# A change to a kernel

A Trainium2 kernel in raw Bass. Each change is traced through the code before it is run; then its result is given, and at the end why.

## The inputs

From the reference program:

~~~python
kernel_name = 'mk_seq_postln_d2_jaxref_r8_37ae21'
~~~

The reference program's inputs, by name, type and shape:

~~~text
L0_attn_x: float32 [4, 1024, 128]
L0_attn_t: float32 [512, 128]
L0_ffn_w_shared_in: float32 [128, 256]
L0_ffn_w_shared_out: float32 [128, 128]
L0_ffn_w1_shared: float32 [128, 256]
L0_ffn_w2: float32 [8, 128, 128]
L0_ffn_w_gate: float32 [128, 8]
L0_ffn_gate_bias: float32 [8]
L1_attn_phazor: float32 [128, 2]
L1_attn_phazor_init: float32 [128, 2]
L1_attn_last_conv_re: float32 [128]
L1_attn_last_conv_im: float32 [128]
L1_ffn_w_shared_in: float32 [128, 256]
L1_ffn_w_shared_out: float32 [128, 128]
L1_ffn_w1_shared: float32 [128, 256]
L1_ffn_w2: float32 [8, 128, 128]
L1_ffn_w_gate: float32 [128, 8]
L1_ffn_gate_bias: float32 [8]
~~~

## The kernel

This version passes the check below. Parts that the changes do not touch are left out, as marked.

~~~python
import numpy as np
import concourse.bass as bass
from concourse import mybir
from contextlib import ExitStack
F32 = mybir.dt.float32
ALU = mybir.AluOpType
ACT = mybir.ActivationFunctionType
AX = mybir.AxisListType
ADD, SUB, MUL = ALU.add, ALU.subtract, ALU.mult
P = 128
BATCH, TIME = 4, 1024
TAPS = 512
CHUNKS = TIME // P
WIDE = BATCH * P
HALF = WIDE // 2
GROUP = 512
TILES = GROUP // P
EXPERTS = 8
EPS = 1e-5
FFT = 1536
BLOCKS = 6
ORDER = [1, 5, 3, 2, 4, 0]
ROOT = float(np.sqrt(3.0) / 2)
ROOT_P = float(1.0 / np.sqrt(P))
GROUPS = 2 * BATCH
UNITS = 2 * GROUPS
ROUTES = 2 * BATCH
NT = 2 * TILES
LOGITS = NT * EXPERTS
DOUBLINGS = 10
SMALL_TABLES = 3
# ... lines 32 to 75 left out
         "k0", "k6"]
INV = ["a", "rm", "cc", "sm", "aR", "t2", "r", "g", "v", "uu", "p", "m", "gv", "s", "um",
       "e", "o", "ep", "t1", "q", "y3", "y0", "y6", "f", "qr", "qm", "w", "y1", "y5", "y7", "y2", "y4"]
U_READY = {1: "V1", 5: "V5", 3: "V3", 2: "re2", 4: "re4", 0: "k6"}
# ... lines 80 to 96 stand in the diff
CH_TURN = {key: i for i, key in enumerate(channel_turns())}
def build(nc, d, out):
    ctx = ExitStack()
    with ctx:
        def sb(name, shape, dt=F32):
            return ctx.enter_context(nc.sbuf_tensor(name, shape, dt))
        def sem(name):
            return ctx.enter_context(nc.semaphore(name))
# ... lines 105 to 109 left out
        third = sb("third", [P, 8704])
        def blocks(ap, n, size):
            return [ap[:, i * size:(i + 1) * size] for i in range(n)]
# ... lines 113 to 117 left out
        fwd = third[:, 0:3072].rearrange("p (k i c) -> p k i c", k=BLOCKS, i=4)
# ... lines 119 to 124 left out
        wbc = [first[:, i * 4096:(i + 1) * 4096].rearrange("p (e c) -> p e c", e=EXPERTS) for i in range(2)]
        sil = blocks(first[:, 8192:9216], 2, GROUP)
        h_shared = blocks(first[:, 9216:10240], 2, GROUP)
        x2T = blocks(second[:, 0:2048], 4, GROUP)
        x2tok = blocks(second[:, 2048:5120], 6, GROUP)
        drive = [blocks(second[:, 5120 + i * 1024:6144 + i * 1024], 2, GROUP) for i in range(2)]
        state = [second[:, 7168 + i * 1024:8192 + i * 1024] for i in range(2)]
# ... lines 132 to 139 stand in the diff
        rank = sb("rank", [P, NT, EXPERTS])
        w_sin = [sb(f"w_sin{l}", [P, 2 * P]) for l in range(2)]
        w_rin = [sb(f"w_rin{l}", [P, 2 * P]) for l in range(2)]
        w_out = [sb(f"w_out{l}", [P, 1 + EXPERTS, P]) for l in range(2)]
        w_gate = [sb(f"w_gate{l}", [P, EXPERTS]) for l in range(2)]
        bias = [sb(f"bias{l}", [P, EXPERTS]) for l in range(2)]
        w_mean = [sb(f"w_mean{l}", [P, 1 + EXPERTS]) for l in range(2)]
        xT = [sb(f"xT{k}", [P, GROUP]) for k in range(GROUPS)]
# ... lines 148 to 160 left out
        euler = sb("euler", [P, 1])
        phazor, phazor_init, last = sb("phazor", [P, 2]), sb("phazor_init", [P, 2]), sb("last", [P, 2])
        col = sb("col", [P, 16])
        powers = sb("powers", [P, DOUBLINGS, 4])
# ... lines 165 to 175 stand in the diff
        gates = nc.dram_tensor("gates", (ROUTES, 2 * EXPERTS * TILES, P), F32).ap()
        x_loaded = [[sem(f"x_loaded{h}_{n}") for n in range(CHUNKS)] for h in range(2)]
        t_loaded, param_loaded = sem("t_loaded"), sem("param_loaded")
        fwd_loaded = [sem(f"fwd_loaded{i}") for i in range(3)]
# ... lines 180 to 185 stand in the diff
        dve_inv = [sem(f"dve_inv{h}") for h in range(2)]
        pool_col, pool_tab, act_tab = sem("pool_col"), sem("pool_tab"), sem("act_tab")
        dve_ln1, pool_ln1, normed1 = sem("dve_ln1"), sem("pool_ln1"), sem("normed1")
        mean_found, centred = sem("mean_found"), sem("centred")
        ch_ready, ch_copied = sem("ch_ready"), sem("ch_copied")
        logits_done, dve_gate, exp_done = sem("logits_done"), sem("dve_gate"), sem("exp_done")
        gate_turned, gate_copied = sem("gate_turned"), sem("gate_copied")
        gate_written = [sem(f"gate_written{i}") for i in range(2)]
        spread_done = [sem(f"spread_done{i}") for i in range(2)]
        gate_done, up_done, silu_done, h_done = (sem(n) for n in ("gate_done", "up_done", "silu_done", "h_done"))
        scaled, y_ready, summed, tok_ready = sem("scaled"), sem("y_ready"), sem("summed"), sem("tok_ready")
        squared, pool_ve, pool_rs, normed = sem("squared"), sem("pool_ve"), sem("pool_rs"), sem("normed")
        driven, scanned, turned, subbed = sem("driven"), sem("scanned"), sem("turned"), sem("subbed")
        z_ready, z_added = sem("z_ready"), sem("z_added")
        squared3, pool_ve3, pool_rs3, normed3 = sem("squared3"), sem("pool_ve3"), sem("pool_rs3"), sem("normed3")
        stored = [sem(f"stored{i}") for i in range(4)]
        x_dram = d["L0_attn_x"].rearrange("b (n p) c -> p n b c", p=P)
        out_dram = out.rearrange("b (g n p) c -> p b g n c", p=P, g=2)
# ... lines 204 to 213 stand in the diff
            sp.dma_start(t_in, d["L0_attn_t"].rearrange("(n p) c -> p n c", p=P)).then_inc(t_loaded, 16)
            for half in range(2):
# ... lines 216 to 224 stand in the diff
                sp.dma_start(w_sin[l][:], d[name + "w_shared_in"]).then_inc(weights_loaded[l], 16)
                sp.dma_start(w_rin[l][:], d[name + "w1_shared"]).then_inc(weights_loaded[l], 16)
                sp.dma_start(w_out[l][:, 0], d[name + "w_shared_out"]).then_inc(weights_loaded[l], 16)
                sp.dma_start(w_out[l][:, 1:], d[name + "w2"].rearrange("e h c -> h e c")).then_inc(weights_loaded[l], 16)
                sp.dma_start(w_gate[l][:], d[name + "w_gate"]).then_inc(weights_loaded[l], 16)
                sp.dma_start(bias[l][:], d[name + "gate_bias"].partition_broadcast(P)).then_inc(weights_loaded[l], 16)
            def write_gates(r):
                sp.wait_ge(gate_copied, r + 1)
                sp.dma_start(gates[r], gateT[r % 2][:]).then_inc(gate_written[r % 2], 16)
            def spread_gates(n):
                r, g = n // 2, n % 2
                if g == 0:
                    sp.wait_ge(gate_written[r % 2], 16 * (r // 2 + 1))
                if n >= 2:
                    sp.wait_ge(scaled, EXPERTS * (n - 1))
                rows = gates[r, g * EXPERTS * TILES:(g + 1) * EXPERTS * TILES].rearrange("a c -> (a c)")
                sp.dma_start(wbc[n % 2].rearrange("p e c -> p (e c)"), rows.partition_broadcast(P)).then_inc(
                    spread_done[n % 2], 16)
            def store(n):
# ... lines 244 to 254 stand in the diff
            for i in range(4):
                sp.wait_ge(stored[i], 16 * 2)
        @block.tensor
        def _(pe):
            mm = nc.tensor.matmul
            def filter_block(i):
                k = ORDER[i]
                if i >= 2:
                    pe.wait_ge(t_kept, 2 * (i - 1))
                for o in range(2):
                    for q in range(2):
                        last_ = mm(t_ps[i % 2][:, o * P:(o + 1) * P], fwd[:, k, 2 * o + q, :], t_u[:, k, q, :],
# ... lines 267 to 273 stand in the diff
                    pe.wait_ge(products, 2 * (6 * half + i + 1))
                else:
                    pe.wait_ge(z_kept, 2 * (6 * half + i + 1))
            def transform_block(turn):
                kind, half, i = TURNS[turn]
                k = ORDER[i]
                bank_free(turn)
                if kind == "f":
                    pe.wait_ge(fwd_step[half], after(FWD, U_READY[k]))
                    matrix, source, done = fwd, u[half][k], x_block
                else:
                    pe.wait_ge(spectra, 2 * (6 * half + i + 1))
# ... lines 286 to 292 stand in the diff
                turn = CH_TURN[(norm, k)]
                if norm == 1:
                    pe.wait_ge(normed1, k + 1)
                    rows = tok1[k % 2]
                elif norm == 2:
                    pe.wait_ge(normed, k + 1)
                    rows = x2tok[k % 6]
                else:
                    pe.wait_ge(normed3, k + 1)
                    rows = x3tok[k % 2]
                if turn:
                    pe.wait_ge(ch_copied, turn)
                for t in range(TILES):
                    last_ = nc.tensor.transpose(to_ch[:, t * P:(t + 1) * P], rows[:, t * P:(t + 1) * P], ident[:])
                last_.then_inc(ch_ready, 1)
            def tokens(n):
# ... lines 309 to 311 left out
                for t in range(TILES):
                    last_ = nc.tensor.transpose(to_tok[:, t * P:(t + 1) * P], ySB[n % 2][:, t * P:(t + 1) * P], ident[:])
                last_.then_inc(tok_ready, 1)
            def tokens3(m):
# ... lines 316 to 323 stand in the diff
                last_.then_inc(z_ready, 1)
            def logits(r):
                l = r // BATCH
                pe.wait_ge(ch_copied, x_turn(2 * r + 1))
                if r:
                    pe.wait_ge(gate_copied, r)
                for t in range(NT):
                    x = xT[2 * (r % BATCH) + t // TILES]
                    last_ = mm(route_ps[:, t * EXPERTS:(t + 1) * EXPERTS], x[:, (t % TILES) * P:(t % TILES + 1) * P],
                               w_gate[l][:], start=True, stop=True)
                last_.then_inc(logits_done, 1)
# ... lines 335 to 361 stand in the diff
                    pe.wait_ge(scaled, EXPERTS * n + e + 1)
                    last_ = mm(y_ps[:], w_out[l][:, 1 + e], hs[(EXPERTS * n + e) % 16], start=False,
                               stop=(e == EXPERTS - 1))
                    if e == EXPERTS - 1:
                        last_.then_inc(y_ready, 1)
# ... lines 367 to 418 stand in the diff
            tokens(UNITS - 1)
# ... lines 420 to 430 stand in the diff
            act.dma_start(rank[:], d["rank"]).then_inc(const_loaded, 16)
            def keep_filter(i):
                k = ORDER[i]
                act.wait_ge(t_block, i + 1)
                run(t_spec[:, k, 0:2], t_ps[i % 2][:, 0:2 * P].rearrange("p (a c) -> p a c", a=2), ACT.Copy).then_inc(t_kept, 1)
                run(t_spec[:, k, 2], t_ps[i % 2][:, 0:P], ACT.Copy).then_inc(t_kept, 1)
            def keep_inverse(turn):
# ... lines 438 to 444 stand in the diff
                    run(junk[:, e], w_out[l][:, e], ACT.Copy, scale=-1.0 / P, accum_out=w_mean[l][:, e:e + 1]).then_inc(mean_found, 1)
                for e in range(1 + EXPERTS):
                    act.wait_ge(mean_found, l * (1 + EXPERTS) + e + 1)
                    run(w_out[l][:, e], w_out[l][:, e], ACT.Identity, bias=w_mean[l][:, e:e + 1]).then_inc(centred, 1)
            def normalise1(k):
                b, g = k // 2, k % 2
                act.wait_ge(pool_ln1, (b + 1) * 3)
                if k >= 2:
                    act.wait_ge(ch_ready, CH_TURN[(1, k - 2)] + 1)
                for t in range(TILES):
                    chunk = g * TILES + t
                    last_ = run(tok1[k % 2][:, t * P:(t + 1) * P], y_all[:, chunk, b, :], ACT.Identity,
                                bias=sh1[:, b, chunk:chunk + 1], scale=rs1[:, b, chunk:chunk + 1])
                last_.then_inc(normed1, 1)
            def copy_channels(norm, k):
                turn = CH_TURN[(norm, k)]
                act.wait_ge(ch_ready, turn + 1)
                if norm == 2:
                    if k >= 4:
# ... lines 464 to 469 stand in the diff
                act.wait_ge(gate_done, 2 * n + kind + 1)
                if n:
                    act.wait_ge(h_done, 2 * n + kind - 1)
                run(sil[kind], gate_ps[:], ACT.Silu).then_inc(silu_done, 1)
            def exponentials(r):
                act.wait_ge(dve_gate, r * GATE_STEPS + 3)
                run(expo[:], shifted[:], ACT.Exp).then_inc(exp_done, 1)
            def copy_gates(r):
                act.wait_ge(gate_turned, r + 1)
                if r >= 2:
                    act.wait_ge(gate_written[r % 2], 16 * (r // 2))
                run(gateT[r % 2][:], r_gateT, ACT.Copy).then_inc(gate_copied, 1)
# ... lines 482 to 485 left out
            def squares(n):
# ... lines 487 to 495 left out
                for t in range(TILES):
                    last_ = run(rows[:, t * P:(t + 1) * P], to_tok[:, t * P:(t + 1) * P], ACT.Square, scale=ROOT_P,
                                accum_out=ssq[n % 2][:, t:t + 1])
                last_.then_inc(squared, 1)
            def normalise(n):
                act.wait_ge(pool_rs, n + 1)
                rows = token_rows(n)
                for t in range(TILES):
                    last_ = run(rows[:, t * P:(t + 1) * P], to_tok[:, t * P:(t + 1) * P], ACT.Copy,
                                scale=rs[n % 2][:, t:t + 1])
                last_.then_inc(normed, 1)
            def squares3(m):
                act.wait_ge(z_added, m + 1)
                if m >= 2:
                    act.wait_ge(pool_ve3, m - 1)
                    act.wait_ge(ch_ready, CH_TURN[(3, m - 2)] + 1)
                for t in range(TILES):
                    last_ = run(x3tok[m % 2][:, t * P:(t + 1) * P], to_tok3[:, t * P:(t + 1) * P], ACT.Square,
                                scale=ROOT_P, accum_out=ssq3[m % 2][:, t:t + 1])
                last_.then_inc(squared3, 1)
            def normalise3(m):
                act.wait_ge(pool_rs3, m + 1)
                for t in range(TILES):
# ... lines 519 to 596 stand in the diff
            normalise(UNITS - 1)
# ... lines 598 to 603 stand in the diff
            nc.gpsimd.memset(euler[:], float(np.e)).then_inc(set_up, 1)
            nc.gpsimd.memset(cosT[:, 0:1], 1.0).then_inc(pool_tab, 1)
            nc.gpsimd.memset(sinT[:, 0:1], 0.0).then_inc(pool_tab, 1)
            zr, zi = powers[:, :, 0], powers[:, :, 1]
            def decay():
                pool.wait_ge(param_loaded, 16 * 4)
# ... lines 610 to 630 left out
            def small_table(j):
                n, re, im = 1 << j, zr[:, j:j + 1], zi[:, j:j + 1]
                done = 2 + 4 * (DOUBLINGS - 1) + 6 * j
# ... lines 634 to 641 left out
            def first_state():
                re, im = zr[:, 0:1], zi[:, 0:1]
                tt(col[:, 8:9], last[:, 1:2], im, MUL).then_inc(pool_col, 1)
                tt(col[:, 9:10], last[:, 1:2], re, MUL).then_inc(pool_col, 1)
                tt(col[:, 12:13], last[:, 0:1], re, MUL).then_inc(pool_col, 1)
                tt(col[:, 13:14], last[:, 0:1], im, MUL).then_inc(pool_col, 1)
# ... lines 648 to 663 stand in the diff
                p0, p1 = prod[turn % 2]
                tt(spec[half][k][0], p0[:, 0:HALF], p0[:, HALF:2 * HALF], SUB).then_inc(spectra, 1)
                tt(spec[half][k][1], p1[:, 0:HALF], p1[:, HALF:2 * HALF], ADD).then_inc(spectra, 1)
# ... lines 667 to 686 left out
                tt(rs3[m % 2][:], ve3[m % 2][:], half_neg[:, 0:TILES], ALU.pow).then_inc(pool_rs3, 1)
            def drive_state(m):
                lo, hi = m % 2 * GROUP, (m % 2 + 1) * GROUP
# ... lines 690 to 695 stand in the diff
                lo, hi = m % 2 * GROUP, (m % 2 + 1) * GROUP
                pool.wait_ge(scanned, 2 * m + 2)
                tt(drive[0][m % 2], state[0][:, lo:hi], cosT[:, lo:hi], MUL).then_inc(turned, 1)
                tt(drive[1][m % 2], state[1][:, lo:hi], sinT[:, lo:hi], MUL).then_inc(turned, 1)
                pool.wait_ge(turned, 2 * m + 2)
                if m >= 2:
                    pool.wait_ge(z_ready, m - 1)
                tt(zT[m % 2], drive[0][m % 2], drive[1][m % 2], SUB).then_inc(subbed, 1)
# ... lines 704 to 716 stand in the diff
                    root3(n - 3)
                if 0 <= n - 2 < GROUPS:
                    turn_state(n - 2)
            decay()
            for j in range(4):
                square_power(j)
            for i in range(BLOCKS):
                product_sums(0, i)
# ... lines 725 to 733 stand in the diff
                small_table(j)
            first_state()
            scale_shift1(2)
            scale_shift1(3)
            for n in range(UNITS):
# ... lines 739 to 741 left out
        def _(dve):
            tt, ts_, stt = nc.vector.tensor_tensor, nc.vector.tensor_scalar, nc.vector.scalar_tensor_tensor
# ... lines 744 to 825 left out
            def keep_filter0():
                i = BLOCKS - 1
                dve.wait_ge(t_block, i + 1)
                dve.wait_ge(const_loaded, 16 * 4)
                tr, ti = t_ps[i % 2][:, 0:P], t_ps[i % 2][:, P:2 * P]
                nc.vector.tensor_copy(t_spec[:, 0, 0, :], tr).then_inc(dve_t0, 1)
                ts_(t_spec[:, 0, 1, :], ti, bin0[:, 1:2], None, MUL).then_inc(dve_t0, 1)
                ts_(t_spec[:, 0, 2, :], ti, bin0[:, 0:1], None, MUL).then_inc(dve_t0, 1)
                dve.wait_ge(dve_t0, 3)
                stt(t_spec[:, 0, 2, :], tr, bin0[:, 1:2], t_spec[:, 0, 2, :], MUL, ADD).then_inc(dve_t0, 1)
# ... lines 836 to 842 stand in the diff
                if turn >= 2:
                    dve.wait_ge(spectra, 2 * (turn - 1))
                x = bank[:].rearrange("p (o b c) -> p o b c", o=2, b=2)
                for which in range(2):
                    t = t_spec[:, k, which:which + 2, :].unsqueeze(2).to_broadcast([P, 2, 2, P])
                    tt(prod[turn % 2][which].rearrange("p (o b c) -> p o b c", o=2, b=2), x, t, MUL).then_inc(products, 1)
            def inverse_transform(half, part):
# ... lines 850 to 923 left out
            def set_rank():
                dve.wait_ge(const_loaded, 16 * 4)
                nc.vector.tensor_copy(r_rank, rank[:]).then_inc(rank_set, 1)
# ... lines 927 to 969 left out
            def hidden(n):
                dve.wait_ge(up_done, 2 * n + 1)
                dve.wait_ge(silu_done, 2 * n + 1)
# ... lines 973 to 984 stand in the diff
                    dve.wait_ge(tok_ready, n - 1)
                tt(ySB[n % 2], y_ps[:], xT[n % GROUPS][:], ADD).then_inc(summed, 1)
            def add_tokens(m):
                dve.wait_ge(z_ready, m + 1)
                tt(to_tok3[:], to_tok3[:], x2tok[m % 6], ADD).then_inc(z_added, 1)
            def scan(m):
                lo, hi = m % 2 * GROUP, (m % 2 + 1) * GROUP
                dve.wait_ge(pool_col, 13)
                for part in range(2):
                    dve.wait_ge(driven, 2 * m + part + 1)
                    if m >= 2:
                        dve.wait_ge(turned, 2 * m - 3 + part)
                    if m % 2:
                        dve.wait_ge(scanned, 2 * m - 1 + part)
# ... lines 999 to 1045 stand in the diff
INPUTS = ["L0_attn_x", "L0_attn_t", "L0_ffn_w_shared_in", "L0_ffn_w_shared_out", "L0_ffn_w1_shared", "L0_ffn_w2",
          "L0_ffn_w_gate", "L0_ffn_gate_bias", "L1_attn_phazor", "L1_attn_phazor_init", "L1_attn_last_conv_re",
          "L1_attn_last_conv_im", "L1_ffn_w_shared_in", "L1_ffn_w_shared_out", "L1_ffn_w1_shared", "L1_ffn_w2",
          "L1_ffn_w_gate", "L1_ffn_gate_bias"]
# ... lines 1050 to 1062 left out
~~~

## The check

Each version is built for the chip and then run in the instruction-level simulator with its race detector on. The run must end, and the outputs must be finite and agree with the reference within bounds. A version can fail by a data race, a semaphore race, a deadlock, NaN or inf, wrong values, a read of memory that it has not written, or a refusal by the build. The simulator fills memory that was never written with NaN and refuses most reads of bytes that still belong to an earlier tile. The race detector takes semaphore waits and drains, with what follows from them, as order. Queue order serves between TensorE's matmuls and transposes, except in the row-tile case below; on another engine it does not order a compute instruction's write after an earlier compute instruction's read, whatever the distance. It also counts as data races, when nothing orders them, two engines on one PSUM bank and 32-partition quadrant, reads included; two matmuls from different row tiles of one tiling mode into one bank and quadrant; and two Pool instructions in which different Q7 cores both read or both write the same 16 partitions, the cores being counted from each operand's start partition. A wait on an engine's compute instruction covers its earlier compute instructions. Most reads of SBUF or PSUM bytes last written under another tensor's name are refused, padding included.

## Change 1, to the kernel above

~~~diff
--- before.py
+++ after.py
@@ -80,17 +80,16 @@
 GATE_STEPS = 17
 def after(steps, name):
     return steps.index(name) + 1
-TURNS = ([("f", 0, i) for i in range(6)] + [("f", 1, i) for i in range(2)] + [("i", 0, i) for i in range(6)]
-         + [("f", 1, i) for i in range(2, 6)] + [("i", 1, i) for i in range(6)])
-ROUTE_SLOT = {2: 2, 4: 3, 5: 4, 7: 5, 9: 6, 11: 7}
-TURN_SLOT = {1: (4, 5), 2: (6, 7)}
+TURNS = [(kind, half, i) for half in range(2) for kind in "fi" for i in range(BLOCKS)]
+ROUTE_SLOT = {1: 2, 2: 3, 5: 4, 7: 5, 9: 6, 11: 7}
+TURN_SLOT = {0: (4, 5), 1: (6, 7)}
 def channel_turns():
     order = [(1, 0), (1, 1), (1, 2), (1, 3)]
     for n in range(UNITS):
+        if 0 <= n - 2 < GROUPS:
+            order.append((2, n - 2))
         if 0 <= n - 4 < GROUPS:
             order.append((3, n - 4))
-        if 0 <= n - 2 < GROUPS:
-            order.append((2, n - 2))
         for k in TURN_SLOT.get(n, ()):
             order.append((1, k))
     return order
@@ -132,8 +131,7 @@
         zT = blocks(second[:, 9216:10240], 2, GROUP)
         x3tok = blocks(second[:, 10240:11264], 2, GROUP)
         ySB = blocks(second[:, 11264:12288], 2, GROUP)
-        tab_tmp = state[0]
-        hs = blocks(third[:, 0:8192], 16, GROUP)
+        hs = blocks(third[:, 0:3072], 6, GROUP) + blocks(third[:, 6144:8192], 4, GROUP) + blocks(third[:, 3072:6144], 6, GROUP)
         bin0 = sb("bin0", [P, 2])
         ident = sb("ident", [P, P])
         centre = sb("centre", [P, P])
@@ -165,11 +163,10 @@
         small_tmp = sb("small_tmp", [P, 16])
         cosT, sinT, in_re, in_im = (sb(n, [P, TIME]) for n in ("cosT", "sinT", "in_re", "in_im"))
         ps = [ctx.enter_context(nc.psum_tensor(f"ps{i}", [P, GROUP], F32)) for i in range(8)]
-        turn_ps = ps[0:3]
+        turn_ps = [ps[turn % 3 + 3 * half] for half in range(2) for turn in range(12)]
         t_ps = [ps[4], ps[5]]
         gate_ps, shared_ps, y_ps, to_tok, to_tok3, to_ch, route_ps = ps[0], ps[1], ps[3], ps[4], ps[5], ps[6], ps[7]
-        def routed_ps(n):
-            return ps[5] if n == 1 else ps[2]
+        routed_ps, h_first = ps[2], xT[GROUPS - 1]
         r_logit, r_key, r_rank, r_rest = (route_ps[:, i * LOGITS:(i + 1) * LOGITS].rearrange("p (a e) -> p a e", a=NT)
                                           for i in range(4))
         r_gateT = route_ps[0:2 * EXPERTS * TILES, 256:256 + P]
@@ -180,6 +177,7 @@
         inv_loaded, const_loaded = sem("inv_loaded"), sem("const_loaded")
         weights_loaded = [sem(f"weights_loaded{l}") for l in range(2)]
         set_up, rank_set = sem("set_up"), sem("rank_set")
+        dve_tab = sem("dve_tab")
         dve_t, fwd_step = sem("dve_t"), [sem(f"fwd_step{h}") for h in range(2)]
         t_block, x_block, t_kept, dve_t0 = sem("t_block"), sem("x_block"), sem("t_kept"), sem("dve_t0")
         products, spectra, z_block, z_kept = sem("products"), sem("spectra"), sem("z_block"), sem("z_kept")
@@ -204,10 +202,8 @@
         def x_turn(n):
             return CH_TURN[(1, n) if n < GROUPS else (3, n - GROUPS)] + 1
         LN1_STEPS = NT + 5
-        def table_steps(j):
-            if j <= SMALL_TABLES:
-                return 2 + 4 * (DOUBLINGS - 1) + 6 * SMALL_TABLES
-            return table_steps(SMALL_TABLES) + 2 * (j - SMALL_TABLES)
+        SMALL_STEPS = 2 + 4 * (DOUBLINGS - 1) + 6 * SMALL_TABLES
+        TABLE_STEPS = 2 * (DOUBLINGS - SMALL_TABLES) + 2
         block = ctx.enter_context(nc.Block())
         @block.sync
         def _(sp):
@@ -216,9 +212,6 @@
                 b = 2 * half
                 for n in (0, 6, 2, 4, 1, 5, 3, 7):
                     sp.dma_start(y_all[:, n, b:b + 2], x_dram[:, n, b:b + 2]).then_inc(x_loaded[half][n], 16)
-                if half == 0:
-                    sp.dma_start(fwd[:, 2:4], d["fwd"][:, 2:4]).then_inc(fwd_loaded[1], 16)
-                    sp.dma_start(fwd[:, 0:5:4], d["fwd"][:, 0:5:4]).then_inc(fwd_loaded[2], 16)
             sp.dma_start(inv, d["inv"]).then_inc(inv_loaded, 16)
             for l in range(2):
                 name = f"L{l}_ffn_"
@@ -244,11 +237,18 @@
                 sp.wait_ge(normed, n + 1)
                 b, g = (n - GROUPS) // 2, n % 2
                 sp.dma_start(out_dram[:, b, g], out_tok[:, n % 4]).then_inc(stored[n % 4], 16)
-            for n in range(-2, UNITS):
-                if n + 2 < UNITS:
-                    if n % 2 == 0:
-                        write_gates((n + 2) // 2)
-                    spread_gates(n + 2)
+            write_gates(0)
+            spread_gates(0)
+            spread_gates(1)
+            write_gates(1)
+            spread = 2
+            for n in range(UNITS):
+                if n - 1 in ROUTE_SLOT:
+                    write_gates(ROUTE_SLOT[n - 1])
+                written = 2 * sum(k < n for k in ROUTE_SLOT) + 4
+                while spread < min(n + 4, written):
+                    spread_gates(spread)
+                    spread += 1
                 if n - 1 >= GROUPS:
                     store(n - 1)
             store(UNITS - 1)
@@ -267,7 +267,10 @@
                                    start=(q == 0), stop=(q == 1))
                 last_.then_inc(t_block, 1)
             def bank_free(turn):
-                if turn < 3:
+                if turn % 12 < 3:
+                    if turn >= 12:
+                        pe.wait_ge(t_kept, 2 * (BLOCKS - 1))
+                        pe.wait_ge(dve_t0, 4)
                     return
                 kind, half, i = TURNS[turn - 3]
                 if kind == "f":
@@ -286,7 +289,7 @@
                     matrix, source, done = inv, spec[half][k], z_block
                 for o in range(2):
                     for q in range(2):
-                        last_ = mm(turn_ps[turn % 3][:, o * HALF:(o + 1) * HALF], matrix[:, k, 2 * o + q, :], source[q],
+                        last_ = mm(turn_ps[turn][:, o * HALF:(o + 1) * HALF], matrix[:, k, 2 * o + q, :], source[q],
                                    start=(q == 0), stop=(q == 1))
                 last_.then_inc(done, 1)
             def channels(norm, k):
@@ -316,8 +319,6 @@
                 pe.wait_ge(subbed, m + 1)
                 if m:
                     pe.wait_ge(normed3, m)
-                else:
-                    pe.wait_ge(scaled, EXPERTS * 2)
                 for t in range(TILES):
                     last_ = mm(to_tok3[:, t * P:(t + 1) * P], zT[m % 2][:, t * P:(t + 1) * P], centre[:],
                                start=True, stop=True)
@@ -335,27 +336,33 @@
             def turn_gates(r):
                 pe.wait_ge(dve_gate, (r + 1) * GATE_STEPS)
                 nc.tensor.transpose(r_gateT, gate[:].rearrange("p g e t -> p (g e t)"), ident[:]).then_inc(gate_turned, 1)
-            def hidden(n):
+            def hidden_shared(n):
                 l, x = n // GROUPS, xT[n % GROUPS]
                 pe.wait_ge(ch_copied, x_turn(n))
                 if n == 0:
-                    pe.wait_ge(z_kept, 24)
+                    pe.wait_ge(z_kept, 12)
                 else:
                     pe.wait_ge(silu_done, 2 * n)
                 mm(gate_ps[:], w_sin[l][:, 0:P], x[:], start=True, stop=True).then_inc(gate_done, 1)
                 if n:
                     pe.wait_ge(h_done, 2 * n - 1)
                 mm(shared_ps[:], w_sin[l][:, P:2 * P], x[:], start=True, stop=True).then_inc(up_done, 1)
+            def hidden_routed(n):
+                l, x = n // GROUPS, xT[n % GROUPS]
                 pe.wait_ge(silu_done, 2 * n + 1)
                 mm(gate_ps[:], w_rin[l][:, 0:P], x[:], start=True, stop=True).then_inc(gate_done, 1)
+                if n == 1:
+                    pe.wait_ge(h_done, 2)
                 if n >= 2:
-                    pe.wait_ge(scaled, EXPERTS * (1 if n == 2 else n))
-                mm(routed_ps(n)[:], w_rin[l][:, P:2 * P], x[:], start=True, stop=True).then_inc(up_done, 1)
+                    pe.wait_ge(scaled, EXPERTS * n)
+                mm(routed_ps[:], w_rin[l][:, P:2 * P], x[:], start=True, stop=True).then_inc(up_done, 1)
             def experts(n, between):
                 l = n // GROUPS
                 pe.wait_ge(centred, (l + 1) * (1 + EXPERTS))
                 if n:
                     pe.wait_ge(summed, n)
+                else:
+                    pe.wait_ge(z_kept, 24)
                 pe.wait_ge(h_done, 2 * n + 1)
                 mm(y_ps[:], w_out[l][:, 0], h_shared[n % 2], start=True, stop=False)
                 for e in range(EXPERTS):
@@ -367,52 +374,62 @@
                     if e in between:
                         between[e]()
             def slot(n):
-                if 0 <= n - 4 < GROUPS:
-                    channels(3, n - 4)
-                if n + 1 < UNITS:
-                    hidden(n + 1)
+                if 2 <= n + 1 < UNITS:
+                    hidden_shared(n + 1)
                 if n:
                     tokens(n - 1)
                 if 0 <= n - 2 < GROUPS:
                     channels(2, n - 2)
+                if 2 <= n + 1 < UNITS:
+                    hidden_routed(n + 1)
+                if n - 1 in ROUTE_SLOT:
+                    turn_gates(ROUTE_SLOT[n - 1])
+                between = {}
+                if 0 <= n - 4 < GROUPS:
+                    between[1] = lambda: channels(3, n - 4)
+                if 0 <= n - 3 < GROUPS:
+                    between[3] = lambda: tokens3(n - 3)
                 if n in ROUTE_SLOT:
-                    logits(ROUTE_SLOT[n])
-                between = {}
-                if 0 <= n - 3 < GROUPS:
-                    between[1] = lambda: tokens3(n - 3)
+                    between[4] = lambda: logits(ROUTE_SLOT[n])
                 if n in TURN_SLOT:
-                    between[3] = lambda: channels(1, TURN_SLOT[n][0])
-                    between[5] = lambda: channels(1, TURN_SLOT[n][1])
+                    between[5] = lambda: channels(1, TURN_SLOT[n][0])
+                    between[6] = lambda: channels(1, TURN_SLOT[n][1])
                 experts(n, between)
-                if n in ROUTE_SLOT:
-                    turn_gates(ROUTE_SLOT[n])
-                if n == 0:
-                    turn_gates(1)
             pe.wait_ge(dve_t, len(T_DVE))
-            for i in range(BLOCKS):
+            for i in range(4):
                 pe.wait_ge(fwd_loaded[i // 2], 16)
                 filter_block(i)
-                transform_block(i)
-            for turn in range(6, 8):
+            transform_block(0)
+            pe.wait_ge(fwd_loaded[2], 16)
+            filter_block(4)
+            transform_block(1)
+            filter_block(5)
+            for turn in range(2, 6):
                 transform_block(turn)
             pe.wait_ge(inv_loaded, 16)
-            for turn in range(8, 18):
+            for turn in range(6, 16):
                 transform_block(turn)
             pe.wait_ge(const_loaded, 16 * 4)
             channels(1, 0)
             channels(1, 1)
             pe.wait_ge(weights_loaded[0], 16 * 6)
             logits(0)
-            for turn in range(18, 20):
-                transform_block(turn)
+            transform_block(16)
+            transform_block(17)
+            hidden_shared(0)
+            turn_gates(0)
+            hidden_routed(0)
+            transform_block(18)
+            transform_block(19)
             channels(1, 2)
+            channels(1, 3)
             transform_block(20)
-            turn_gates(0)
-            channels(1, 3)
+            logits(1)
             for turn in range(21, 24):
                 transform_block(turn)
-            hidden(0)
-            logits(1)
+            hidden_shared(1)
+            hidden_routed(1)
+            turn_gates(1)
             pe.wait_ge(weights_loaded[1], 16 * 6)
             for n in range(UNITS):
                 slot(n)
@@ -420,11 +437,9 @@
         @block.scalar
         def _(act):
             run = nc.scalar.activation
-            act.dma_start(phazor[:], d["L1_attn_phazor"]).then_inc(param_loaded, 16)
-            act.dma_start(phazor_init[:], d["L1_attn_phazor_init"]).then_inc(param_loaded, 16)
-            act.dma_start(last[:, 0:1], d["L1_attn_last_conv_re"].rearrange("(p o) -> p o", o=1)).then_inc(param_loaded, 16)
-            act.dma_start(last[:, 1:2], d["L1_attn_last_conv_im"].rearrange("(p o) -> p o", o=1)).then_inc(param_loaded, 16)
             act.dma_start(fwd[:, 1:6:4], d["fwd"][:, 1:6:4]).then_inc(fwd_loaded[0], 16)
+            act.dma_start(fwd[:, 2:4], d["fwd"][:, 2:4]).then_inc(fwd_loaded[1], 16)
+            act.dma_start(fwd[:, 0:5:4], d["fwd"][:, 0:5:4]).then_inc(fwd_loaded[2], 16)
             act.dma_start(bin0[:], d["bin0"]).then_inc(const_loaded, 16)
             act.dma_start(ident[:], d["ident"]).then_inc(const_loaded, 16)
             act.dma_start(centre[:], d["centre"]).then_inc(const_loaded, 16)
@@ -438,7 +453,7 @@
                 _, half, i = TURNS[turn]
                 act.wait_ge(z_block, 6 * half + i + 1)
                 for o in range(2):
-                    run(u[half][ORDER[i]][o], turn_ps[turn % 3][:, o * HALF:(o + 1) * HALF], ACT.Copy).then_inc(z_kept, 1)
+                    run(u[half][ORDER[i]][o], turn_ps[turn][:, o * HALF:(o + 1) * HALF], ACT.Copy).then_inc(z_kept, 1)
             def centre_weights(l):
                 act.wait_ge(weights_loaded[l], 16 * 6)
                 for e in range(1 + EXPERTS):
@@ -464,6 +479,8 @@
                         act.wait_ge(driven, 2 * (k - 3))
                     target = x2T[k % 4]
                 else:
+                    if norm == 1 and k == GROUPS - 1:
+                        act.wait_ge(scaled, EXPERTS)
                     target = xT[k][:]
                 run(target, to_ch[:], ACT.Copy).then_inc(ch_copied, 1)
             def silu(n, kind):
@@ -519,78 +536,81 @@
                     last_ = run(x3tok[m % 2][:, t * P:(t + 1) * P], to_tok3[:, t * P:(t + 1) * P], ACT.Copy,
                                 scale=rs3[m % 2][:, t:t + 1])
                 last_.then_inc(normed3, 1)
-            def double_tables(j):
-                n, re, im = 1 << j, powers[:, j, 0:1], powers[:, j, 1:2]
-                act.wait_ge(pool_tab, table_steps(j))
-                run(cosT[:, n:2 * n], cosT[:, 0:n], ACT.Copy, scale=re).then_inc(act_tab, 1)
-                run(tab_tmp[:, 0:n], sinT[:, 0:n], ACT.Copy, scale=im).then_inc(act_tab, 1)
+            def table_products(j):
+                n, im = 1 << j, powers[:, j, 1:2]
+                act.wait_ge(pool_tab, SMALL_STEPS)
+                if j > SMALL_TABLES:
+                    act.wait_ge(dve_tab, 2 * (j - SMALL_TABLES))
+                run(cosT[:, n:2 * n], sinT[:, 0:n], ACT.Copy, scale=im).then_inc(act_tab, 1)
                 run(sinT[:, n:2 * n], cosT[:, 0:n], ACT.Copy, scale=im).then_inc(act_tab, 1)
-                run(tab_tmp[:, 512:512 + n], sinT[:, 0:n], ACT.Copy, scale=re).then_inc(act_tab, 1)
-            def input_factors():
-                re, im = phazor_init[:, 0:1], phazor_init[:, 1:2]
-                act.wait_ge(pool_tab, table_steps(DOUBLINGS))
-                run(in_re[:], cosT[:], ACT.Copy, scale=re).then_inc(act_tab, 1)
-                run(state[0], sinT[:], ACT.Copy, scale=im).then_inc(act_tab, 1)
-                run(in_im[:], cosT[:], ACT.Copy, scale=im).then_inc(act_tab, 1)
-                run(state[1], sinT[:], ACT.Copy, scale=re).then_inc(act_tab, 1)
+            def factor_products():
+                act.wait_ge(dve_tab, TABLE_STEPS - 2)
+                run(in_re[:], sinT[:], ACT.Copy, scale=phazor_init[:, 1:2]).then_inc(act_tab, 1)
+                run(in_im[:], sinT[:], ACT.Copy, scale=phazor_init[:, 0:1]).then_inc(act_tab, 1)
             def slot(n):
-                if 0 <= n - 4 < GROUPS:
-                    copy_channels(3, n - 4)
                 if 2 <= n + 1 < UNITS:
                     silu(n + 1, 0)
-                    silu(n + 1, 1)
                 if n:
                     squares(n - 1)
                 if 0 <= n - 2 < GROUPS:
                     copy_channels(2, n - 2)
+                if 2 <= n + 1 < UNITS:
+                    silu(n + 1, 1)
                 if n:
                     normalise(n - 1)
+                if n == 2:
+                    factor_products()
+                if n - 1 in ROUTE_SLOT:
+                    copy_gates(ROUTE_SLOT[n - 1])
+                if 0 <= n - 4 < GROUPS:
+                    copy_channels(3, n - 4)
+                if 0 <= n - 3 < GROUPS:
+                    squares3(n - 3)
+                if n == 0:
+                    table_products(7)
+                if n == 1:
+                    table_products(9)
                 if n in TURN_SLOT:
                     for k in TURN_SLOT[n]:
                         normalise1(k)
                         copy_channels(1, k)
                 if n == 0:
-                    exponentials(1)
-                    act.wait_ge(dve_inv[1], len(INV))
-                    for j in range(SMALL_TABLES, 7):
-                        double_tables(j)
-                    copy_gates(1)
-                if n == 1:
-                    for j in range(7, DOUBLINGS):
-                        double_tables(j)
-                    input_factors()
-                    centre_weights(1)
+                    table_products(8)
                 if n in ROUTE_SLOT:
                     exponentials(ROUTE_SLOT[n])
                 if 0 <= n - 3 < GROUPS:
-                    squares3(n - 3)
                     normalise3(n - 3)
-                if n in ROUTE_SLOT:
-                    copy_gates(ROUTE_SLOT[n])
             for i in range(BLOCKS - 1):
                 keep_filter(i)
-            for turn in range(8, 14):
+            centre_weights(0)
+            for turn in range(6, 12):
                 keep_inverse(turn)
+            centre_weights(1)
             normalise1(0)
             normalise1(1)
             copy_channels(1, 0)
             copy_channels(1, 1)
             exponentials(0)
+            silu(0, 0)
+            copy_gates(0)
+            silu(0, 1)
             normalise1(2)
+            normalise1(3)
             keep_inverse(18)
             keep_inverse(19)
             copy_channels(1, 2)
-            normalise1(3)
+            copy_channels(1, 3)
             keep_inverse(20)
-            copy_gates(0)
-            copy_channels(1, 3)
+            exponentials(1)
             for turn in range(21, 24):
                 keep_inverse(turn)
-            silu(0, 0)
-            silu(0, 1)
-            centre_weights(0)
+            table_products(3)
             silu(1, 0)
+            table_products(4)
             silu(1, 1)
+            table_products(5)
+            copy_gates(1)
+            table_products(6)
             for n in range(UNITS):
                 slot(n)
             squares(UNITS - 1)
@@ -598,6 +618,10 @@
         @block.gpsimd
         def _(pool):
             tt, ts_ = nc.gpsimd.tensor_tensor, nc.gpsimd.tensor_scalar
+            pool.dma_start(phazor[:], d["L1_attn_phazor"]).then_inc(param_loaded, 16)
+            pool.dma_start(phazor_init[:], d["L1_attn_phazor_init"]).then_inc(param_loaded, 16)
+            pool.dma_start(last[:, 0:1], d["L1_attn_last_conv_re"].rearrange("(p o) -> p o", o=1)).then_inc(param_loaded, 16)
+            pool.dma_start(last[:, 1:2], d["L1_attn_last_conv_im"].rearrange("(p o) -> p o", o=1)).then_inc(param_loaded, 16)
             nc.gpsimd.memset(half_neg[:], -0.5).then_inc(set_up, 1)
             nc.gpsimd.memset(eps[:], EPS).then_inc(set_up, 1)
             nc.gpsimd.memset(half_pos[:], 0.5).then_inc(set_up, 1)
@@ -648,16 +672,6 @@
                 pool.wait_ge(pool_col, 11)
                 tt(col[:, 10:11], col[:, 12:13], col[:, 8:9], SUB).then_inc(pool_col, 1)
                 tt(col[:, 11:12], col[:, 13:14], col[:, 9:10], ADD).then_inc(pool_col, 1)
-            def add_tables(j):
-                n = 1 << j
-                pool.wait_ge(act_tab, 4 * (j - SMALL_TABLES + 1))
-                tt(cosT[:, n:2 * n], cosT[:, n:2 * n], tab_tmp[:, 0:n], SUB).then_inc(pool_tab, 1)
-                tt(sinT[:, n:2 * n], sinT[:, n:2 * n], tab_tmp[:, 512:512 + n], ADD).then_inc(pool_tab, 1)
-            def add_factors():
-                pool.wait_ge(act_tab, 4 * (DOUBLINGS - SMALL_TABLES + 1))
-                tt(in_re[:], in_re[:], state[0], ADD).then_inc(pool_tab, 1)
-                tt(in_im[:], in_im[:], state[1], SUB).then_inc(pool_tab, 1)
-                pool.wait_ge(pool_tab, table_steps(DOUBLINGS) + 2)
             def product_sums(half, i):
                 k, turn = ORDER[i], 6 * half + i
                 pool.wait_ge(products, 2 * (turn + 1))
@@ -690,6 +704,8 @@
                 pool.wait_ge(ch_copied, CH_TURN[(2, m)] + 1)
                 if m >= 2:
                     pool.wait_ge(subbed, m - 1)
+                else:
+                    pool.wait_ge(dve_tab, TABLE_STEPS)
                 tt(drive[0][m % 2], x2T[m % 4], in_re[:, lo:hi], MUL).then_inc(driven, 1)
                 tt(drive[1][m % 2], x2T[m % 4], in_im[:, lo:hi], MUL).then_inc(driven, 1)
             def turn_state(m):
@@ -704,13 +720,6 @@
             def slot(n):
                 if n:
                     root(n - 1)
-                if n == 0:
-                    for j in range(SMALL_TABLES, 7):
-                        add_tables(j)
-                if n == 1:
-                    for j in range(7, DOUBLINGS):
-                        add_tables(j)
-                    add_factors()
                 if 0 <= n - 2 < GROUPS:
                     drive_state(n - 2)
                 if 0 <= n - 3 < GROUPS:
@@ -725,9 +734,8 @@
                 if 4 + i < DOUBLINGS - 1:
                     square_power(4 + i)
             product_sums(1, 0)
-            product_sums(1, 1)
             scale_shift1(0)
-            for i in range(2, BLOCKS):
+            for i in range(1, BLOCKS):
                 product_sums(1, i)
             scale_shift1(1)
             for j in range(SMALL_TABLES):
@@ -836,7 +844,7 @@
                 dve.wait_ge(dve_t0, 4)
             def multiply_spectra(half, i):
                 k, turn = ORDER[i], 6 * half + i
-                bank = turn_ps[TURNS.index(("f", half, i)) % 3]
+                bank = turn_ps[TURNS.index(("f", half, i))]
                 if half == 0 and k != 0:
                     dve.wait_ge(t_kept, 2 * (i + 1))
                 dve.wait_ge(x_block, turn + 1)
@@ -973,12 +981,14 @@
                 tt(h_shared[n % 2], shared_ps[:], sil[0], MUL).then_inc(h_done, 1)
                 dve.wait_ge(up_done, 2 * n + 2)
                 dve.wait_ge(silu_done, 2 * n + 2)
-                tt(routed_ps(n)[:], routed_ps(n)[:], sil[1], MUL).then_inc(h_done, 1)
+                target = routed_ps if n else h_first
+                tt(target[:], routed_ps[:], sil[1], MUL).then_inc(h_done, 1)
             def scale_rows(n):
                 dve.wait_ge(spread_done[n % 2], 16 * (n // 2 + 1))
                 dve.wait_ge(h_done, 2 * n + 2)
+                rows = routed_ps if n else h_first
                 for e in range(EXPERTS):
-                    tt(hs[(EXPERTS * n + e) % 16], routed_ps(n)[:], wbc[n % 2][:, e], MUL).then_inc(scaled, 1)
+                    tt(hs[(EXPERTS * n + e) % 16], rows[:], wbc[n % 2][:, e], MUL).then_inc(scaled, 1)
             def add_input(n):
                 dve.wait_ge(y_ready, n + 1)
                 if n >= 2:
@@ -999,47 +1009,73 @@
                     start = state[part][:, lo - 1:lo] if m % 2 else col[:, 10 + part:11 + part]
                     nc.vector.tensor_tensor_scan(state[part][:, lo:hi], col[:, 6:7].to_broadcast([P, GROUP]),
                                                  drive[part][m % 2], start, MUL, ADD).then_inc(scanned, 1)
+            def table_sums(j):
+                n, re, done = 1 << j, powers[:, j, 0:1], 2 * (j - SMALL_TABLES)
+                dve.wait_ge(act_tab, done + 2)
+                if done:
+                    dve.wait_ge(dve_tab, done)
+                stt(cosT[:, n:2 * n], cosT[:, 0:n], re, cosT[:, n:2 * n], MUL, SUB).then_inc(dve_tab, 1)
+                stt(sinT[:, n:2 * n], sinT[:, 0:n], re, sinT[:, n:2 * n], MUL, ADD).then_inc(dve_tab, 1)
+            def factor_sums():
+                dve.wait_ge(act_tab, TABLE_STEPS)
+                stt(in_re[:], cosT[:], phazor_init[:, 0:1], in_re[:], MUL, ADD).then_inc(dve_tab, 1)
+                stt(in_im[:], cosT[:], phazor_init[:, 1:2], in_im[:], MUL, SUB).then_inc(dve_tab, 1)
             def slot(n):
                 if n:
                     add_input(n - 1)
                 if 2 <= n + 1 < UNITS:
                     hidden(n + 1)
+                if n == 2:
+                    factor_sums()
+                if 2 <= n + 1 < UNITS:
                     scale_rows(n + 1)
                 if 0 <= n - 3 < GROUPS:
                     add_tokens(n - 3)
                 if n in ROUTE_SLOT:
                     route(ROUTE_SLOT[n])
+                if n == 1:
+                    table_sums(9)
                 if 0 <= n - 2 < GROUPS:
                     scan(n - 2)
             filter_sums()
             for piece in range(6):
                 forward_transform(0, piece)
-            for i in range(BLOCKS):
-                if i == BLOCKS - 1:
-                    keep_filter0()
+            for i in range(3):
                 multiply_spectra(0, i)
-                forward_transform(1, i)
+            keep_filter0()
+            for i in range(3, 6):
+                multiply_spectra(0, i)
+            set_rank()
+            for piece in range(4):
+                forward_transform(1, piece)
+            inverse_transform(0, 0)
+            forward_transform(1, 4)
+            forward_transform(1, 5)
             multiply_spectra(1, 0)
-            multiply_spectra(1, 1)
-            set_rank()
-            inverse_transform(0, 0)
             inverse_transform(0, 1)
             moments1(0)
+            multiply_spectra(1, 1)
             multiply_spectra(1, 2)
             multiply_spectra(1, 3)
-            moments1(1)
+            route(0)
             multiply_spectra(1, 4)
             multiply_spectra(1, 5)
-            route(0)
+            moments1(1)
+            hidden(0)
+            route(1)
             inverse_transform(1, 0)
+            scale_rows(0)
+            table_sums(3)
             inverse_transform(1, 1)
-            hidden(0)
+            table_sums(4)
+            hidden(1)
+            table_sums(5)
+            scale_rows(1)
+            table_sums(6)
             moments1(2)
-            scale_rows(0)
+            table_sums(7)
             moments1(3)
-            hidden(1)
-            scale_rows(1)
-            route(1)
+            table_sums(8)
             for n in range(UNITS):
                 slot(n)
             add_input(UNITS - 1)
~~~

### Trace

1. The diff, in its order.
 - `TURNS` becomes half-major. `ROUTE_SLOT`, `TURN_SLOT` and `channel_turns` shift.
 - `tab_tmp` goes. `hs` slots 0-5 take `third[0:3072]`, 6-9 take 6144:8192, 10-15 take 3072:6144.
 - `turn_ps` becomes a 24-entry list: ps0-2 for half 0, ps3-5 for half 1. `routed_ps` is ps2 and `h_first` is `xT[7]`.
 - `dve_tab`, `SMALL_STEPS` and `TABLE_STEPS` are new.
 - SP: the fwd loads leave; the gate write and spread loop is new.
 - PE: `bank_free`, `tokens3`, `hidden_shared`/`hidden_routed`, `experts`, `slot` and the prologue change.
 - ACT: fwd DMAs, the `copy_channels` wait, table products and the order change.
 - Pool: parameter DMAs arrive, table adds leave, `drive_state` gains a wait.
 - DVE: `hidden`, `scale_rows`, table sums and the order change.

2. Banks of the transforms. Turns 0-11 use ps0,1,2 in rotation; turns 12-23 use ps3,4,5. Turns 12-14 have `pe.wait_ge(t_kept, 10)` and `dve_t0, 4`, which cover every reader of `t_ps` (ps4, ps5). Turn 15 waits on turn 12's products, turn 18 on turn 15's, turn 21 on `z_kept` 14. `multiply_spectra` indexes the same list. The rotation is closed.

3. Does `hidden_shared(0)` enter ps0 and ps1 too early? It waits `z_kept` 12, and ACT increments twice for each of turns 6-11, so all half-0 banks have been read, ps2 included. `experts(0)` enters ps3 after `z_kept` 24. `tokens` (ps4) and `tokens3` (ps5) follow it on PE, so the removed wait `scaled, EXPERTS * 2` is not missed: unit 1 no longer uses ps5.

4. `h_first`. `hidden(0)` reads ps2, writes `xT[7]` and raises `h_done` to 2. `hidden_routed(1)` overwrites ps2 only after `h_done` 2; unit 2 waits `scaled` 16. `copy_channels(1,7)` overwrites `xT[7]` after `scaled` 8, which is the last read in `scale_rows(0)`. No earlier writer of `xT[7]` appears.

5. `hs` over `third`. `scale_rows(0)` writes slots 0-7, the fwd region and 6144:7168. PE's last fwd read is turn 17, before `hidden_shared(0)`, whose `up_done` DVE waits on. DVE's own earlier reads of `third` precede `h_done` 2, and the wait on it covers them. `scale_rows(1)` writes 7168:8192 and 3072:6144 after `h_done` 4, which follows `up_done` 3, issued after turn 23. Later reuse waits on `y_ready` through `add_input`.

6. Tables. Products: `cosT[n:2n] = sin*im`, `sinT[n:2n] = cos*im`. Sums: `cos*re - cosT` and `sin*re + sinT`, which is the angle addition removed from Pool. Counts: j=3 needs `act_tab` 2; j=6 needs 8 and `dve_tab` 6; j=9 needs 14 and 12. `TABLE_STEPS` is 16; factors wait `dve_tab` 14, then `act_tab` 16. `in_re = cos*p_re + sin*p_im` and `in_im = cos*p_im - sin*p_re`, as before. Pool waits `dve_tab` 16 before m=0. `powers` and `phazor_init` reach DVE and ACT through `pool_tab` and Pool's `param_loaded` wait.

7. Prologue deadlock? PE logits(0) follows turn 15, which needs products of (1,0). DVE has issued (1,0) to (1,3) before `route(0)`. Turns 16 and 17 need (1,1) and (1,2). ACT's `silu(0,0)` then gets `gate_done`, `copy_gates(0)` gets `gate_turned` 1 from `turn_gates(0)`, and `hidden_routed(0)` follows `silu_done` 1. `normalise1(2)` needs `pool_ln1` 6: Pool reaches `scale_shift1(1)` after products (1,5) and `moments1(1)`, both before DVE's `route(1)`. `logits(1)` then finds `gate_copied` 1 and the copied channels. The chain ends.

8. Tables against gates. ACT: product 3, silu(1,0), product 4 (`dve_tab` 2 after `scale_rows(0)`), silu(1,1), product 5 (`dve_tab` 4), `copy_gates(1)`, product 6. DVE: sum 3, inverse, sum 4, hidden(1), sum 5, `scale_rows(1)`, sum 6. `scale_rows(1)` needs only spread 1, issued before `write_gates(1)`. No cycle.

9. SP loop. n=0 issues spreads 2 and 3 (`scaled` 8 and 16). n=2 writes route 2 and issues 4 and 5 (24, 32). n=3 writes route 3 and issues 6. n=4 issues 7. n=6 writes route 4 and issues 8 and 9. n=12 writes route 7 and issues 14 and 15 (104, 112). Each spread comes before its `scale_rows` in slot n-1. Stores 8-11 come before the `out_tok` reuse by units 12-15. It closes.

10. Slots. Channel turns run (2), (3), (1) in the list, on PE and on ACT. At n=5, `channels(3,1)` is between e=1 and 2 and logits(4) after e=4, so `x_turn(9)` is met. `logits(3)` in slot 2 needs `gate_copied` 3, given by `copy_gates(2)` earlier in ACT's slot. In slot 2, `factor_sums` waits for ACT, which needs only Pool's `root(1)`; Pool then waits on `dve_tab`. In slot 15 there is no unit 16.

11. Aliases under `first`. `silu(0,0)` and spreads 0 and 1 now may run before products (1,4) and (1,5) are consumed. Do `prod` or other live buffers share `first[0:9216]`? The lines placing `prod`, `u`, `spec`, `junk` are left out, so nothing printed shows an overlap. The earlier `centre_weights`, and `inverse_transform(0,0)` between forward pieces 3 and 4, rest on unseen scratch too. This stays open.

12. Weighing. The printed counts, banks, arithmetic and order all close. The riskiest shown access is the `xT[7]` overwrite, closed by `act.wait_ge(scaled, EXPERTS)`. What remains is a data race through an unseen alias, which is possible but not shown. The forecast is a pass.

Verdict before the run: it passes the check (chance of passing: 69 in 100).

### Result

The version passed the check. It also gave the right result on a Trainium2 chip.

## Why change 1 passed

A near version failed with a data race:

~~~text
RaceCondition: Single-core race (core 0)
WRITE(third) without proper synchronization with prior op READ(third) which is PE instruction #154, but this WRITE is only synchronized with PE instructions through #153.
Prior Instruction I-386 :  PE Matmult wait:S[spectra]>=24 out=[dt.float32@ps5_set:[[512, 128], [1, 256]]] in=[dt.float32@second_set+7168:[[12288, 128], [1, 256]], dt.float32@third_set+3072:[[8704, 128], [1, 128]]] start_tensor_calc=True stop_tensor_calc=False tile_size=(128, 128) tile_position=(0, 0) 
[cut]
~~~

From that version to this one:

~~~diff
--- before.py
+++ after.py
@@ -132,5 +132,5 @@
         x3tok = blocks(second[:, 10240:11264], 2, GROUP)
         ySB = blocks(second[:, 11264:12288], 2, GROUP)
-        hs = blocks(third[:, 0:8192], 16, GROUP)
+        hs = blocks(third[:, 0:3072], 6, GROUP) + blocks(third[:, 6144:8192], 4, GROUP) + blocks(third[:, 3072:6144], 6, GROUP)
         bin0 = sb("bin0", [P, 2])
         ident = sb("ident", [P, P])
~~~

The easiest break is `hs` landing on the inverse matrices in `third[:, 3072:6144]`. `scale_rows(0)` fills slots 0-7 while PE may still have inverse turn 23 to do. `hidden_shared(0)` and `hidden_routed(0)` are issued before turn 18, so `h_done` 2 orders nothing after turn 17. DVE's earlier `route(1)` needs `logits(1)`, which PE issues after turn 20, and the message puts the write behind PE instruction #153, the one just before the matmul it names.

In the near version, `hs = blocks(third[:, 0:8192], 16, GROUP)` put slot 6 at 3072:3584. The message's matmul waits `spectra` >= 24, writes ps5 and reads `third` from 3072. That is turn 23, `ORDER[5]` = 0, inverse block 0. The printed part of the message does not name the write's instruction. Only the `hs` line differs between the versions, and slot 6 is the only slot over those columns, so it is a slot 6 product; `scale_rows(0)` is the first to write that slot.

The passing line gives slots 0-5 the forward matrices, last read at turn 17, and moves slots 6-7 to 6144:7168. Slots 10-15 hold 3072:6144 and are first written by `scale_rows(1)`. That waits `h_done` 4, behind `up_done` 3, whose matmul PE issues after turn 23.

The rule, from the message and the stated check: a write needs a wait or a drain, or what follows from them, covering every earlier read of the same bytes on another engine.

The trace in hindsight. Step 5 decided it: it places `scale_rows(0)` on the forward region and 6144:7168, and puts 3072:6144 behind `up_done` 3, after turn 23. It does not say that slot 6 on inverse block 0 would have raced, and step 12 ranks the `xT[7]` overwrite as riskiest instead. Step 5 rests on left-out lines for the tenants of 6144:8192, and step 11 for the places of `prod`, `u`, `spec` and `junk`. The simulator pass settles the alias doubt of step 11 for the checker; the chip run shows a right result only.

To carry over. When a reused buffer's first writer moves ahead of part of another engine's work, map each slot to the old data under it and check that the wait before its first write covers that data's last read.
